# A change to a kernel

A Trainium2 kernel in raw Bass. Each change is traced through the code before it is run; then its result is given, and at the end why.

## The inputs

From the reference program:

~~~python
kernel_name = 'mk_macaron_d1_jaxref_r8_9f1245'
~~~

The reference program's inputs, by name, type and shape:

~~~text
L0_attn_hidden_states: float32 [16, 256, 128]
L0_attn_rel_pos: float32 [1]
L0_attn_Wq: float32 [128, 128]
L0_attn_Wk: float32 [128, 128]
L0_attn_Wv: float32 [128, 128]
L0_attn_Wo: float32 [128, 128]
L0_ffn_router_w: float32 [128, 8]
L0_ffn_router_b: float32 [8]
L0_ffn_W1: float32 [8, 128, 512]
L0_ffn_b1: float32 [8, 512]
L0_ffn_W2: float32 [8, 512, 128]
L0_ffn_b2: float32 [8, 128]
~~~

## The kernel

This version passes the check below. Parts that the changes do not touch are left out, as marked.

~~~python
from contextlib import ExitStack
import concourse.bass as bass
from concourse import mybir
FP32 = mybir.dt.float32
FP32R = mybir.dt.float32r
BF16 = mybir.dt.bfloat16
I32 = mybir.dt.int32
U32 = mybir.dt.uint32
ALU = mybir.AluOpType
ACT = mybir.ActivationFunctionType
AXX = mybir.AxisListType.X
SEQS, SEQ_LEN, D = 16, 256, 128
EXPERTS, FF = 8, 512
HEADS = 8
HEAD_DIM = D // HEADS
EPS = 1e-5
TILE = 128
ROWS = SEQS * SEQ_LEN
ROW_TILES = ROWS // TILE
PAIR = SEQ_LEN // TILE
PAIRS = ROW_TILES // PAIR
TOP_K = 2
PICKS = TOP_K * ROW_TILES
FF_CHUNKS = FF // TILE
SLOT_TILES = PICKS + EXPERTS - 1
EXPERT_STEP = FF + FF_CHUNKS
WEIGHT_LOADS = 2 * EXPERTS + 7
HOT = 8
FAR_BELOW = -3.0e38
AHEAD = 7
NOWHERE = float(1 << 20)
CONST_COLUMNS = {}
# ... lines 33 to 38 left out
CONST_WIDTH = _at
class Step:
    def __init__(self, c, turn=None, unroll=1):
        self.c, self.turn, self.unroll = c, turn, unroll
    @property
    def n(self):
        return self.c if self.turn is None else self.turn * self.unroll + self.c
    def after(self, k):
        return Step(self.c + k, self.turn, self.unroll)
    def within(self, count):
        return self.turn is not None or 0 <= self.c < count
    def slot(self, ring):
        return self.c % ring
    def round(self, ring):
        return self.c // ring if self.turn is None else self.turn * (self.unroll // ring) + self.c // ring
def wait_step(eng, sem, step, per=1):
    if step.turn is None and step.c < 0:
        return
    eng.wait_ge(sem, (step.n + 1) * per)
def wait_slot(eng, sems, step, per=16):
    if step.turn is None and step.c < 0:
        return
    ring = len(sems)
    eng.wait_ge(sems[step.slot(ring)], (step.round(ring) + 1) * per)
def run_steps(eng, count, unroll, lag, lead, body, group=None, tail=0):
    first = unroll + lag
    turns = max(0, (count - lead - tail - first) // unroll)
    for c in range(-lead, first):
        body(Step(c))
    if turns:
        with eng.Fori(0, turns) as turn:
            if group is not None:
                group(Step(first, turn, unroll))
            for c in range(first, first + unroll):
                body(Step(c, turn, unroll))
    for c in range(first + turns * unroll, count + lag):
        body(Step(c))
def build(nc, x_in, router_w, router_b, W1, b1, W2, b2, Wq, Wk, Wv, Wo, consts_in, score_decay_in, out):
    ctx = ExitStack()
    with ctx:
        def sb(name, shape, dt=FP32):
            return ctx.enter_context(nc.sbuf_tensor(name, shape, dt))
        def psum(name, width):
            return ctx.enter_context(nc.psum_tensor(name, [TILE, width], FP32))
        def sem(name):
            return ctx.enter_context(nc.semaphore(name))
        def sems(names, suffix):
            return {n: sem(f"{n}_{suffix}") for n in names.split()}
        def ring(name, count):
            return [sem(f"{name}_{i}") for i in range(count)]
        norm_rows = nc.dram_tensor("norm_rows", (ROWS, D), FP32, kind="Internal").ap()
        pick_rows = nc.dram_tensor("pick_rows", (TOP_K * ROWS, D), FP32, kind="Internal").ap()
        slot_rows = nc.dram_tensor("slot_rows", (SLOT_TILES * TILE, D), FP32, kind="Internal").ap()
# ... lines 92 to 99 left out
        bias_router = sb("bias_router", [TILE, EXPERTS])
        w1 = sb("w1", [D, EXPERTS * EXPERT_STEP])
        w2 = sb("w2", [TILE, EXPERTS * EXPERT_STEP])
        bias2 = sb("bias2", [TILE, EXPERTS * EXPERT_STEP])
        bias1_rows = sb("bias1_rows", [EXPERTS * FF_CHUNKS, TILE])
# ... lines 105 to 118 left out
        def per_expert(name, dt=FP32):
            return sb(name, [TILE, ROW_TILES, EXPERTS], dt)
        best = sb("best", [TILE, TOP_K, ROW_TILES])
        is_best = per_expert("is_best")
        ranked = per_expert("ranked")
# ... lines 124 to 134 left out
        place = per_expert("place")
        place_f = sb("place_f", [TILE, ROW_TILES, TOP_K])
        place_i = sb("place_i", [TILE, PICKS], I32)
        place_part_i = sb("place_part_i", [TILE, 2, PICKS], I32)
# ... lines 139 to 141 left out
        gap_sum = sb("gap_sum", [TILE, ROW_TILES])
        gate = sb("gate", [TILE, TOP_K, ROW_TILES])
        place_high_bf = sb("place_high_bf", [TILE, PICKS], BF16)
        q_or_hot = sb("q_or_hot", [TILE, 2 * HEADS * SEQ_LEN])
# ... lines 146 to 151 left out
        slot_row_f = sb("slot_row_f", [TILE, SLOT_TILES])
        slot_row_sum = sb("slot_row_sum", [TILE, SLOT_TILES])
        slot_row_i = sb("slot_row_i", [TILE, SLOT_TILES], I32)
        spare = sb("spare", [TILE, SLOT_TILES])
        slot_table = sb("slot_table", [TILE, SLOT_TILES + AHEAD, 2], U32)
        past_end = sb("past_end", [TILE, SLOT_TILES, EXPERTS - 1])
        tile_start = sb("tile_start", [TILE, SLOT_TILES])
        tile_expert_f = sb("tile_expert_f", [TILE, SLOT_TILES])
        expert_offset = sb("expert_offset", [TILE, SLOT_TILES], I32)
        row_index = sb("row_index", [TILE, 4 * 2], U32)
        got = sb("got", [TILE, 4, D])
        got_t = sb("got_t", [D, 2, TILE])
        w1_now = sb("w1_now", [D, 2, EXPERT_STEP])
        hidden_t = sb("hidden_t", [TILE, 2, FF])
        result = sb("result", [TILE, 4, D])
        back_index = sb("back_index", [TILE, 2 * PAIR * TOP_K], U32)
        back = sb("back", [TILE, 4, PAIR, TOP_K, D])
        q_blocks = q_or_hot[:, :].rearrange("p (u h i) -> p u h i", u=2, h=HEADS)
        k_t = sb("k_t", [D, 2, SEQ_LEN])
        q_later = sb("q_later", [D, 2, TILE])
        k_first = sb("k_first", [TILE, 2, D])
        V_STEP = TILE + HEAD_DIM
        v_blocks = sb("v_blocks", [TILE, 2, PAIR, HEADS * V_STEP])
        state = sb("state", [D, 2, D])
        weights = sb("weights", [TILE, PAIR, HEADS * TILE])
        o_t = sb("o_t", [D, SEQ_LEN])
        def v_diagonal(u, c):
            return v_blocks[:, u, c, :].rearrange("p (h s) -> p h s", s=V_STEP)[:, :, 0:HEAD_DIM]
        bank01, bank23 = psum("bank01", 1024), psum("bank23", 1024)
        bank4, bank5, bank6, bank7 = (psum(f"bank{i}", 512) for i in range(4, 8))
        ps_scores = [bank01, bank23]
        ps_got_t = [bank01[:, 0:TILE], bank01[:, 512:512 + TILE]]
        ps_hidden_t = [bank4, bank5]
        ps_result = [bank6[:, 0:D], bank7[:, 0:D]]
        consts_loaded, router_loaded, weights_loaded = sem("consts_loaded"), sem("router_loaded"), sem("weights_loaded")
        x_loaded, x_rest_loaded = sem("x_loaded"), sem("x_rest_loaded")
        consts_ready, bias1_ps, bias1_ready = sem("consts_ready"), sem("bias1_ps"), sem("bias1_ready")
        router_zeroed, table_zeroed, v_zeroed = sem("router_zeroed"), sem("table_zeroed"), sem("v_zeroed")
        prep = [sems("stats_done moments_done var_ready inv_ready dev_ready offset_ready norm_ready norm_t_ps "
                     "norm_t_ready "
                     "logits_ps logits_ready", f"prep{f}") for f in range(2)]
        rows_stored = [ring(f"rows_stored_prep{f}", 2) for f in range(2)]
        route = [sems("chain picked ranks_ps gap_ready exp_ready high_ready column_ready base_ready low_ready "
                      "table_ps rows_ready experts_ready", f"route{f}") for f in range(2)]
        expert = [sems("index_copied got_t_ps got_t_ready w1_copied hidden_t_ps hidden_t_ready result_ps "
                       "result_ready", f"ffn{f}") for f in range(2)]
        gathered = [ring(f"gathered_ffn{f}", 4) for f in range(2)]
        result_stored = [ring(f"result_stored_ffn{f}", 4) for f in range(2)]
        back_gathered, back_loaded = ring("back_gathered", 2), ring("back_loaded", 4)
        comb = [sems("index_copied first_added added", f"back{f}") for f in range(2)]
        att = sems("stats_done moments_done var_ready inv_ready dev_ready offset_ready norm_ready norm_t_ps "
                   "norm_t_ready qkv_ps k_ready kv_ready q_later_ready state_ps state_ready scores_ps0 scores_ps1 weights_ready0 "
                   "weights_ready1 o_ps o_ready proj_ps x_ready", "att")
        out_stored = ring("out_stored", 2)
        SCORES_PS = [att["scores_ps0"], att["scores_ps1"]]
        WEIGHTS_READY = [att["weights_ready0"], att["weights_ready1"]]
        def x_pair(step):
            return x[:, bass.ds(step.n * (PAIR * D), PAIR * D)]
        block = ctx.enter_context(nc.Block())
        @block.sync
        def _(sp):
            def rows_of(a, b):
                return x_in[a:b, :, :].rearrange("b (t p) d -> p (b t) d", p=TILE)
            sp.dma_start(x[:, 0:4 * PAIR * D].rearrange("p (t d) -> p t d", d=D), rows_of(0, 4)).then_inc(x_loaded, 16)
            sp.dma_start(x[:, 4 * PAIR * D:].rearrange("p (t d) -> p t d", d=D), rows_of(4, SEQS))\
              .then_inc(x_rest_loaded, 16)
            def store_norm(f, b, which):
                wait_step(sp, prep[f]["norm_ready"], b)
                sp.dma_start(norm_rows.rearrange("(p c) d -> p (c d)", p=TILE)[:, bass.ds(b.n * (PAIR * D), PAIR * D)],
                             norm[:, which, b.slot(2), :]).then_inc(rows_stored[f][b.slot(2)], 16)
            def store_and_load(e):
                b = Step(e.c * 2, e.turn, e.unroll * 2)
                store_norm(0, b, 1)
                sp.dma_start(w1[:, bass.ds(e.n * EXPERT_STEP, FF)], W1[bass.ds(e.n, 1), :, :].rearrange("e p f -> p (e f)"))\
                  .then_inc(weights_loaded, 16)
                store_norm(0, b.after(1), 1)
                sp.dma_start(w2[:, bass.ds(e.n * EXPERT_STEP, FF)].rearrange("p (c d) -> p c d", d=D),
                             W2[bass.ds(e.n, 1), :, :].rearrange("e (c p) d -> p (e c) d", p=TILE))\
                  .then_inc(weights_loaded, 16)
            def store_result(f, j):
                wait_step(sp, expert[f]["result_ready"], j)
                sp.dma_start(slot_rows[bass.ds(j.n * TILE, TILE), :], result[:, j.slot(4), :])\
                  .then_inc(result_stored[f][j.slot(4)], 16)
            def load_back(b):
                wait_step(sp, comb[1]["added"], b.after(-4), PAIR)
                sp.dma_start(back[:, b.slot(4), :, :, :].rearrange("p t k d -> p (t k d)"),
                             pick_rows.rearrange("(p c) d -> p (c d)", p=TILE)
                             [:, bass.ds(b.n * (PAIR * TOP_K * D), PAIR * TOP_K * D)])\
                  .then_inc(back_loaded[b.slot(4)], 16)
            def store_out(b):
                wait_step(sp, comb[1]["added"], b, PAIR)
                sp.dma_start(out[bass.ds(b.n, 1), :, :].rearrange("b (t p) d -> p (b t) d", p=TILE),
                             x_pair(b).rearrange("p (t d) -> p t d", d=D)).then_inc(out_stored[b.slot(2)], 16)
            def last_step(b):
                if b.after(3).within(PAIRS):
                    load_back(b.after(3))
                if b.within(PAIRS):
                    store_out(b)
            run_steps(sp, EXPERTS, 1, 0, 0, store_and_load)
            sp.dma_start(bias1_rows[:, :], b1.rearrange("e (c p) -> (e c) p", p=TILE)).then_inc(weights_loaded, 16)
            sp.dma_start(bias2[:, :].rearrange("p (e f) -> p e f", e=EXPERTS)[:, :, 0:D],
                         b2.rearrange("e d -> (e d)").partition_broadcast(TILE)
                           .rearrange("p (e d) -> p e d", e=EXPERTS)).then_inc(weights_loaded, 16)
            for w, source in ((w_q[:, :], Wq), (w_kv[:, 0:D], Wk), (w_kv[:, D:2 * D], Wv), (w_o[:, :], Wo),
                              (score_decay[:, :], score_decay_in)):
                sp.dma_start(w, source).then_inc(weights_loaded, 16)
            run_steps(sp, SLOT_TILES, 4, 0, 0, lambda j: store_result(0, j))
            run_steps(sp, PAIRS, 2, 0, 0, lambda b: store_norm(1, b, 1))
            for s in range(4):
                sp.wait_ge(result_stored[1][s], len(range(s, SLOT_TILES, 4)) * 16)
            run_steps(sp, PAIRS, 4, 0, 3, last_step)
            for s in range(2):
                sp.wait_ge(out_stored[s], PAIRS // 2 * 16)
        @block.gpsimd
        def _(pool):
            nc.gpsimd.memset(slot_table[:, :, :].rearrange("p j c -> p (j c)"), 0).then_inc(table_zeroed, 1)
            nc.gpsimd.memset(v_blocks[:, :, :, :].rearrange("p a b c -> p (a b c)"), 0.0).then_inc(v_zeroed, 1)
            def copy_row_index(f, j):
                nc.gpsimd.tensor_copy(row_index[:, j.slot(4) * 2:j.slot(4) * 2 + 2],
                                      slot_table[:, bass.ds(j.n, 1), :].rearrange("p a c -> p (a c)"))\
                  .then_inc(expert[f]["index_copied"], 1)
            def gather_tile(f, j):
                n = j.slot(4) * 2
                nc.gpsimd.indirect_dma_start(
                    out=got[:, j.slot(4), :], out_offset=None, in_=norm_rows,
                    in_offset=bass.IndirectOffsetOnAxis(ap=row_index[:, n:n + 1], axis=0))\
                  .then_inc(gathered[f][j.slot(4)], 16)
            def gather_step(j):
                wait_step(pool, expert[0]["index_copied"], j)
                wait_step(pool, expert[0]["got_t_ps"], j.after(-4))
                if j.after(1).within(SLOT_TILES):
                    wait_slot(pool, gathered[0], j.after(1 - 4))
                    copy_row_index(0, j.after(1))
                gather_tile(0, j)
            def gather_scatter_step(j):
                done = j.after(-AHEAD)
                wait_step(pool, expert[1]["index_copied"], j)
                if j.within(SLOT_TILES):
                    wait_step(pool, expert[1]["got_t_ps"], j.after(-4))
                if done.within(SLOT_TILES):
                    wait_step(pool, expert[1]["result_ready"], done)
                if j.after(1).within(SLOT_TILES + AHEAD):
                    if j.after(1 - 4).within(SLOT_TILES):
                        wait_slot(pool, gathered[1], j.after(1 - 4))
                    wait_slot(pool, result_stored[1], done.after(1 - 4))
                    copy_row_index(1, j.after(1))
                if j.within(SLOT_TILES):
                    gather_tile(1, j)
                if done.within(SLOT_TILES):
                    n = j.slot(4) * 2 + 1
                    nc.gpsimd.indirect_dma_start(
                        out=pick_rows, out_offset=bass.IndirectOffsetOnAxis(ap=row_index[:, n:n + 1], axis=0),
                        in_=result[:, done.slot(4), :], in_offset=None, bounds_check=TOP_K * ROWS - 1,
                        oob_is_err=False).then_inc(result_stored[1][done.slot(4)], 16)
            def copy_back_index(b):
                u = b.slot(2)
                nc.gpsimd.tensor_copy(back_index[:, u * 4:u * 4 + 4],
                                      place_i[:, bass.ds(b.n * (PAIR * TOP_K), PAIR * TOP_K)].bitcast(U32))\
                  .then_inc(comb[0]["index_copied"], 1)
            def gather_back(b):
                u = b.slot(2)
                wait_step(pool, comb[0]["index_copied"], b)
                wait_step(pool, comb[0]["added"], b.after(-2), PAIR)
                if b.after(1).within(PAIRS):
                    wait_slot(pool, back_gathered, b.after(1 - 2), 16 * 4)
                    copy_back_index(b.after(1))
                for t in range(PAIR):
                    for k in range(TOP_K):
                        n = u * 4 + t * TOP_K + k
                        nc.gpsimd.indirect_dma_start(
                            out=back[:, u, t, k, :], out_offset=None, in_=slot_rows,
                            in_offset=bass.IndirectOffsetOnAxis(ap=back_index[:, n:n + 1], axis=0))\
                          .then_inc(back_gathered[u], 16)
            def table_and_rows(f):
                pool.wait_ge(route[f]["rows_ready"], 1)
                for s in range(2):
                    pool.wait_ge(rows_stored[f][s], PAIRS // 2 * 16)
            def column_numbers(f):
                def group(g):
                    u = g.slot(2)
                    wait_step(pool, route[f]["high_ready"], g)
                    wait_step(pool, route[f]["table_ps"], g.after(-2))
                    nc.gpsimd.tensor_tensor(high_value[:, u, :, 0, :], high_hot[:, u, :, :],
                                            column_bf[:, bass.ds(g.n * HOT, HOT)].unsqueeze(2)
                                            .to_broadcast([TILE, HOT, SLOT_TILES]), ALU.mult)\
                      .then_inc(route[f]["column_ready"], 1)
                run_steps(pool, PICKS // HOT, 2, 0, 0, group)
            column_numbers(0)
            table_and_rows(0)
            copy_row_index(0, Step(0))
            run_steps(pool, SLOT_TILES, 4, 0, 0, gather_step, tail=1)
            for s in range(4):
                pool.wait_ge(result_stored[0][s], len(range(s, SLOT_TILES, 4)) * 16)
            copy_back_index(Step(0))
            run_steps(pool, PAIRS, 2, 0, 0, gather_back, tail=1)
            column_numbers(1)
            table_and_rows(1)
            copy_row_index(1, Step(0))
            run_steps(pool, SLOT_TILES, 4, 8, 0, lambda j: gather_scatter_step(j)
                      if j.within(SLOT_TILES + AHEAD) else None)
        @block.scalar
        def _(act):
            act.dma_start(consts[:, :], consts_in).then_inc(consts_loaded, 16)
            act.dma_start(w_router[:, 0:EXPERTS], router_w).then_inc(router_loaded, 16)
            act.dma_start(bias_router[:, :], router_b.partition_broadcast(TILE)).then_inc(router_loaded, 16)
            def invert_deviation(s, b, which):
                u = b.slot(2)
                wait_step(act, s["inv_ready"], b)
                nc.scalar.activation(inv_dev[:, which, u, :], inv_var[:, which, u, :], ACT.Sqrt)\
                  .then_inc(s["dev_ready"], 1)
            def normalise(s, b, which, reader, stored=None):
                u = b.slot(2)
                wait_step(act, s["offset_ready"], b)
                wait_step(act, reader, b.after(-2))
                if stored is not None:
                    wait_slot(act, stored, b.after(-2))
                for t in range(PAIR):
                    last = nc.scalar.activation(norm[:, which, u, t * D:(t + 1) * D],
                                                x[:, bass.ds((b.n * PAIR + t) * D, D)], ACT.Identity,
                                                bias=offset_dev[:, which, u, t:t + 1],
                                                scale=inv_dev[:, which, u, t:t + 1])
                last.then_inc(s["norm_ready"], 1)
            def copy_norm_t(s, b, which, ps, readers):
                wait_step(act, s["norm_t_ps"], b)
                wait_step(act, readers, b.after(-2))
                nc.scalar.activation(norm_t[:, which, b.slot(2), :], ps, ACT.Copy)\
                  .then_inc(s["norm_t_ready"], 1)
            def first_prep(b):
                if b.after(1).within(PAIRS):
                    normalise(prep[0], b.after(1), 1, prep[0]["norm_t_ps"], rows_stored[0])
                if b.after(2).within(PAIRS):
                    invert_deviation(prep[0], b.after(2), 1)
                if b.within(PAIRS):
                    copy_norm_t(prep[0], b, 1, (bank6, bank7)[b.slot(2)][:, 0:SEQ_LEN], prep[0]["logits_ps"])
            def exp_gap(f):
                act.wait_ge(route[f]["gap_ready"], 1)
                nc.scalar.activation(gap_exp[:, :], gap[:, :], ACT.Exp).then_inc(route[f]["exp_ready"], 1)
            def pick_bases(f):
                def group(g):
                    u = g.slot(2)
                    wait_step(act, route[f]["high_ready"], g)
                    wait_step(act, route[f]["table_ps"], g.after(-2))
                    nc.scalar.activation(high_value[:, u, :, 1, :], high_hot[:, u, :, :], ACT.Copy,
                                         scale=const["pick_base"]).then_inc(route[f]["base_ready"], 1)
                run_steps(act, PICKS // HOT, 2, 0, 0, group)
            def copy_got_t(f, j):
                wait_step(act, expert[f]["got_t_ps"], j)
                wait_step(act, expert[f]["hidden_t_ps"], j.after(-2))
                nc.scalar.activation(got_t[:, j.slot(2), :], ps_got_t[j.slot(2)], ACT.Copy)\
                  .then_inc(expert[f]["got_t_ready"], 1)
            def relu_tile(f, j):
                u = j.slot(2)
                wait_step(act, expert[f]["hidden_t_ps"], j)
                wait_step(act, expert[f]["result_ps"], j.after(-2))
                for c in range(FF_CHUNKS):
                    last = nc.scalar.activation(hidden_t[:, u, c * TILE:(c + 1) * TILE],
                                                ps_hidden_t[u][:, c * TILE:(c + 1) * TILE], ACT.Relu,
                                                bias=w1_now[:, u, FF + c:FF + c + 1])
                last.then_inc(expert[f]["hidden_t_ready"], 1)
            def expert_step(f, s):
                if s.after(1).within(SLOT_TILES):
                    relu_tile(f, s.after(1))
                if s.after(3).within(SLOT_TILES):
                    copy_got_t(f, s.after(3))
            def copy_queries(b):
                u = b.slot(2)
                wait_step(act, att["qkv_ps"], b)
                wait_step(act, SCORES_PS[1], b.after(-2))
                for h in range(HEADS):
                    nc.scalar.activation(q_blocks[:, u, h, :], bank4[:, 0:SEQ_LEN], ACT.Copy,
                                         scale=const["head_rows"][:, h:h + 1])
                nc.scalar.activation(k_t[:, u, :], bank4[:, SEQ_LEN:2 * SEQ_LEN], ACT.Copy)\
                  .then_inc(att["k_ready"], 1)
            def copy_o(b):
                wait_step(act, att["o_ps"], b)
                wait_step(act, att["proj_ps"], b.after(-1))
                nc.scalar.activation(o_t[:, :], bank7[:, 0:SEQ_LEN], ACT.Copy).then_inc(att["o_ready"], 1)
            def middle(s):
                if s.after(-1).within(PAIRS):
                    invert_deviation(prep[1], s.after(-1), 1)
# ... lines 432 to 453 left out
        def _(dve):
# ... lines 455 to 460 left out
            nc.vector.tensor_copy(before_bf[:, :], const["before"])
# ... lines 462 to 464 left out
            def carry_wait():
                nc.vector.memset(wait_carrier[:, :], 0.0)
# ... lines 467 to 482 left out
            def scale_mean(s, b, which):
                u = b.slot(2)
                wait_step(dve, s["dev_ready"], b)
                wait_step(dve, s["norm_ready"], b.after(-2))
                nc.vector.scalar_tensor_tensor(offset_dev[:, which, u, :], moments[:, which, u, :, 0], -1.0,
                                               inv_dev[:, which, u, :], ALU.mult, ALU.mult)\
                  .then_inc(s["offset_ready"], 1)
            def add_router_bias(s, b, ps):
                wait_step(dve, s["logits_ps"], b)
                nc.vector.tensor_tensor(
                    logits[:, bass.ds(b.n * PAIR, PAIR), :],
                    ps.rearrange("p (t c) -> p t c", t=PAIR)[:, :, 0:EXPERTS],
                    bias_router[:, :].unsqueeze(1).to_broadcast([TILE, PAIR, EXPERTS]), ALU.add)\
                  .then_inc(s["logits_ready"], 1)
            def first_prep(b):
                if b.turn is None and b.c + 2 == 4:
                    dve.wait_ge(x_rest_loaded, 16)
                if b.after(1).within(PAIRS):
                    scale_mean(prep[0], b.after(1), 1)
                if b.after(2).within(PAIRS):
                    take_stats(prep[0], b.after(2), 1)
                if b.after(-1).within(PAIRS):
                    add_router_bias(prep[0], b.after(-1),
                                    (bank6, bank7)[b.after(-1).slot(2)][:, SEQ_LEN:2 * SEQ_LEN])
            def route_rows(f):
                r = route[f]
                done = [0]
                def link(ins):
                    done[0] += 1
                    ins.then_inc(r["chain"], 1)
                    dve.wait_ge(r["chain"], done[0])
                def over_experts(a):
                    return a.unsqueeze(2).to_broadcast([TILE, ROW_TILES, EXPERTS])
# ... lines 516 to 536 left out
                link(nc.vector.tensor_tensor_scan(running[:, :], ones_row[:, :],
                                                  counts[:, :, :].rearrange("p e t -> p (e t)"), 0.0,
                                                  ALU.mult, ALU.add))
                running_e = running[:, :].rearrange("p (e t) -> p e t", e=EXPERTS)
                nc.vector.tensor_copy(total[:, 1:EXPERTS + 1], running_e[:, :, ROW_TILES - 1])
                link(nc.vector.tensor_tensor(counts[:, :, :], running_e, counts[:, :, :], ALU.subtract))
                link(nc.vector.scalar_tensor_tensor(padded_i[:, :], total[:, 1:EXPERTS + 1], float(TILE - 1),
                                                    total[:, 0:EXPERTS], ALU.add, ALU.subtract))
                link(nc.vector.tensor_scalar(padded_i[:, :], padded_i[:, :], -TILE, None, ALU.bitwise_and))
                link(nc.vector.tensor_copy(padded_f[:, :], padded_i[:, :]))
                link(nc.vector.tensor_tensor_scan(ends[:, 1:EXPERTS + 1], ones_row[:, 0:EXPERTS], padded_f[:, :],
                                                  0.0, ALU.mult, ALU.add))
                link(nc.vector.tensor_tensor(shift[:, :], ends[:, 0:EXPERTS], total[:, 0:EXPERTS], ALU.subtract))
                link(nc.vector.tensor_tensor(counts[:, :, :], counts[:, :, :],
                                             shift[:, :].unsqueeze(2).to_broadcast([TILE, EXPERTS, ROW_TILES]),
                                             ALU.add))
                link(nc.vector.tensor_tensor(place[:, :, :],
                                             bank4[:, 0:256].rearrange("p (t e) -> p t e", e=EXPERTS),
                                             counts[:, :, :].rearrange("p e t -> p t e"), ALU.add))
                for k in range(TOP_K):
                    link(nc.vector.tensor_tensor(ranked[:, :, :], pick[k][:, :, :], place[:, :, :], ALU.mult))
                    link(nc.vector.tensor_reduce(place_f[:, :, k], ranked[:, :, :], AXX, ALU.add))
                link(nc.vector.tensor_copy(place_i[:, :], place_f[:, :, :].rearrange("p t k -> p (t k)")))
                nc.vector.tensor_scalar(place_part_i[:, 0, :], place_i[:, :], TILE - 1, None, ALU.bitwise_and)
# ... lines 561 to 564 left out
                def hot_group(g):
                    u = g.slot(2)
                    wait_step(dve, r["table_ps"], g.after(-2))
                    nc.vector.tensor_tensor(high_hot[:, u, :, :],
                                            column_bf[:, 0:SLOT_TILES].unsqueeze(1).to_broadcast([TILE, HOT, SLOT_TILES]),
                                            place_high_bf[:, bass.ds(g.n * HOT, HOT)].unsqueeze(2)
                                            .to_broadcast([TILE, HOT, SLOT_TILES]), ALU.is_equal)\
                      .then_inc(r["high_ready"], 1)
                    for i in range(HOT):
                        last = nc.vector.tensor_scalar(low_hot[:, u, i, :], column_bf[:, :],
                                                       place_low[:, bass.ds(g.n * HOT + i, 1)], None, ALU.is_equal)
                    last.then_inc(r["low_ready"], 1)
                run_steps(dve, PICKS // HOT, 2, 0, 0, hot_group)
                dve.wait_ge(table_zeroed, 1)
                dve.wait_ge(r["table_ps"], PICKS // HOT)
                link(nc.vector.tensor_copy(slot_row_f[:, :], bank5[:, 0:SLOT_TILES]))
                link(nc.vector.tensor_tensor(slot_row_sum[:, :], slot_row_f[:, :],
                                             bank5[:, SLOT_TILES:2 * SLOT_TILES], ALU.add))
                link(nc.vector.tensor_scalar(slot_row_i[:, :], slot_row_sum[:, :], -float(PICKS), 0.0, ALU.add,
                                             ALU.max))
                if f == 1:
                    link(nc.vector.tensor_scalar(spare[:, :], slot_row_sum[:, :], 0.0, NOWHERE, ALU.is_equal,
                                                 ALU.mult))
                    nc.vector.scalar_tensor_tensor(slot_table[:, AHEAD:, 1], slot_row_sum[:, :], -float(PICKS), spare[:, :],
                                                   ALU.add, ALU.add)
                nc.vector.tensor_scalar(slot_table[:, 0:SLOT_TILES, 0].bitcast(I32), slot_row_i[:, :],
                                        TOP_K.bit_length() - 1, None, ALU.logical_shift_right).then_inc(r["rows_ready"], 1)
                link(nc.vector.tensor_tensor(
                    past_end[:, :, :], tile_start[:, :].unsqueeze(2).to_broadcast([TILE, SLOT_TILES, EXPERTS - 1]),
                    ends[:, 1:EXPERTS].unsqueeze(1).to_broadcast([TILE, SLOT_TILES, EXPERTS - 1]), ALU.is_ge))
                link(nc.vector.tensor_reduce(tile_expert_f[:, :], past_end[:, :, :], AXX, ALU.add))
                nc.vector.tensor_scalar(expert_offset[:, :], tile_expert_f[:, :], float(EXPERT_STEP), None, ALU.mult)\
                  .then_inc(r["experts_ready"], 1)
                dve.wait_ge(r["exp_ready"], 1)
                link(nc.vector.tensor_scalar(gap_sum[:, :], gap_exp[:, :], 2.0, 2.0, ALU.mult, ALU.add))
                link(nc.vector.reciprocal(gate[:, 0, :], gap_sum[:, :]))
                link(nc.vector.tensor_tensor(gate[:, 1, :], gate[:, 0, :], gap_exp[:, :], ALU.mult))
            offsets = {}
            def load_offsets(first, count):
                _, values = nc.values_load_multi_w_load_instructions(
                    expert_offset[0:1, bass.ds(first.n, count)], engines=[mybir.EngineType.DVE], min_val=0,
                    max_val=(EXPERTS - 1) * EXPERT_STEP,
                    skip_runtime_bounds_check_because="a sum of EXPERTS - 1 comparisons times EXPERT_STEP")
                for i in range(count):
                    offsets[first.turn is None, first.c + i] = values[i]
            def offset(j):
                key = (j.turn is None, j.c)
                if key not in offsets:
                    load_offsets(j, 1)
                return offsets[key]
            def copy_w1(f, j):
                at = offset(j)
                wait_step(dve, expert[f]["hidden_t_ready"], j.after(-2))
                nc.vector.tensor_copy(w1_now[:, j.slot(2), :], w1[:, bass.ds(at, EXPERT_STEP)])\
                  .then_inc(expert[f]["w1_copied"], 1)
            def add_bias2(f, j):
                at = offset(j)
                wait_step(dve, expert[f]["result_ps"], j)
                wait_slot(dve, result_stored[f], j.after(-4))
                nc.vector.tensor_tensor(result[:, j.slot(4), :], ps_result[j.slot(2)], bias2[:, bass.ds(at, D)],
                                        ALU.add).then_inc(expert[f]["result_ready"], 1)
            def expert_step(f, s):
                if s.within(SLOT_TILES):
                    add_bias2(f, s)
                if s.after(3).within(SLOT_TILES):
                    copy_w1(f, s.after(3))
            def run_experts(f):
                offsets.clear()
                run_steps(dve, SLOT_TILES, 4, 0, 3, lambda s: expert_step(f, s),
                          group=lambda first: load_offsets(first, 7))
            def add_pick(f, k, b):
                u = b.slot(2) if f == 0 else b.slot(4)
                if k:
                    wait_step(dve, comb[f]["first_added"], b, PAIR)
                elif f == 0:
                    wait_slot(dve, back_gathered, b, 16 * 4)
                else:
                    wait_slot(dve, back_loaded, b)
                for t in range(PAIR):
                    row = x[:, bass.ds((b.n * PAIR + t) * D, D)]
                    nc.vector.scalar_tensor_tensor(row, back[:, u, t, k, :],
                                                   gate[:, k, bass.ds(b.n * PAIR + t, 1)], row, ALU.mult, ALU.add)\
                      .then_inc(comb[f]["added" if k else "first_added"], 1)
            def last_adds(s):
                if s.after(1).within(PAIRS):
                    add_pick(1, 0, s.after(1))
                if s.within(PAIRS):
                    add_pick(1, 1, s)
            def weigh_scores(b, c):
                wait_step(dve, SCORES_PS[c], b)
                wait_step(dve, att["o_ps"], b.after(-1))
                nc.vector.tensor_tensor(weights[:, c, :], ps_scores[c][:, :], score_decay[:, :], ALU.mult)\
                  .then_inc(WEIGHTS_READY[c], 1)
            def copy_keys_values(b):
                u = b.slot(2)
                wait_step(dve, att["qkv_ps"], b)
                wait_step(dve, att["o_ps"], b.after(-2))
                nc.vector.tensor_tensor(k_first[:, u, :], bank5[:, 0:D], const["key_decay"], ALU.mult)
                for c in range(PAIR):
                    last = nc.vector.tensor_copy(v_diagonal(u, c), bank5[:, D * (1 + c):D * (2 + c)]
                                                 .rearrange("p (h e) -> p h e", h=HEADS))
                last.then_inc(att["kv_ready"], 1)
            def decay_queries(b):
                wait_step(dve, att["k_ready"], b)
                nc.vector.tensor_tensor(q_later[:, b.slot(2), :], bank4[:, TILE:SEQ_LEN], const["query_decay"],
                                        ALU.mult).then_inc(att["q_later_ready"], 1)
            def mask_state(b):
                wait_step(dve, att["state_ps"], b)
                nc.vector.tensor_tensor(state[:, b.slot(2), :], bank5[:, 3 * D:4 * D], const["same_head"], ALU.mult)\
                  .then_inc(att["state_ready"], 1)
            def add_projection(b):
                wait_step(dve, att["proj_ps"], b)
                nc.vector.tensor_tensor(x_pair(b), x_pair(b), bank7[:, SEQ_LEN:2 * SEQ_LEN], ALU.add)\
                  .then_inc(att["x_ready"], 1)
            def middle(s):
                if s.within(PAIRS):
                    weigh_scores(s, 1)
                if s.after(2).within(PAIRS):
                    add_pick(0, 0, s.after(2))
                    add_pick(0, 1, s.after(2))
                    wait_step(dve, comb[0]["added"], s.after(2), PAIR)
                    take_stats(att, s.after(2), 0)
                if s.after(-1).within(PAIRS):
# ... lines 688 to 701 left out
                    wait_step(dve, att["x_ready"], s)
                    take_stats(prep[1], s, 1)
            dve.wait_ge(x_loaded, 16)
            run_steps(dve, PAIRS, 4, 1, 2, first_prep)
            dve.wait_ge(prep[0]["logits_ready"], PAIRS)
            route_rows(0)
            dve.wait_ge(route[0]["experts_ready"], 1)
            dve.wait_ge(weights_loaded, 16 * WEIGHT_LOADS)
            dve.wait_ge(bias1_ps, 1)
            nc.vector.tensor_copy(w1[:, :].rearrange("p (e f) -> p e f", e=EXPERTS)[:, :, FF:EXPERT_STEP],
                                  bank6[:, 0:EXPERTS * FF_CHUNKS].rearrange("p (e c) -> p e c", e=EXPERTS))\
              .then_inc(bias1_ready, 1)
            dve.wait_ge(bias1_ready, 1)
            dve.wait_ge(v_zeroed, 1)
            run_experts(0)
            run_steps(dve, PAIRS, 2, 2, 2, middle)
            dve.wait_ge(prep[1]["logits_ready"], PAIRS)
            route_rows(1)
            dve.wait_ge(route[1]["experts_ready"], 1)
            run_experts(1)
            run_steps(dve, PAIRS, 4, 0, 1, last_adds)
        @block.tensor
        def _(pe):
            identity = const["identity"]
            def transpose_norm(s, b, which, ps):
                wait_step(pe, s["norm_ready"], b)
                for t in range(PAIR):
                    last = nc.tensor.transpose(ps[:, t * TILE:(t + 1) * TILE],
                                               norm[:, which, b.slot(2), t * D:(t + 1) * D], identity)
                last.then_inc(s["norm_t_ps"], 1)
            def router(s, b, ps):
                wait_step(pe, s["norm_t_ready"], b)
                for t in range(PAIR):
                    last = nc.tensor.matmul(ps[:, t * TILE:(t + 1) * TILE],
                                            norm_t[:, 1, b.slot(2), t * TILE:(t + 1) * TILE], w_router[:, :],
                                            start=True, stop=True)
                last.then_inc(s["logits_ps"], 1)
            def first_prep(s):
                b = s.after(1)
                if b.within(PAIRS):
                    wait_step(pe, prep[0]["logits_ready"], b.after(-2))
                    transpose_norm(prep[0], b, 1, (bank6, bank7)[b.slot(2)][:, 0:SEQ_LEN])
                if s.within(PAIRS):
                    router(prep[0], s, (bank6, bank7)[s.slot(2)][:, SEQ_LEN:2 * SEQ_LEN])
            def route_rows(f):
                r = route[f]
                pe.wait_ge(r["picked"], 1)
                flat = picked_bf[:, :, :].rearrange("p t e -> p (t e)")
                nc.tensor.matmul(bank4[:, 0:256], before_bf[:, :], flat, start=True, stop=True)
                nc.tensor.matmul(bank4[:, 256:512], ones_bf[:, :], flat, start=True, stop=True)\
                  .then_inc(r["ranks_ps"], 1)
                def table_group(g):
                    u = g.slot(2)
                    wait_step(pe, r["low_ready"], g)
                    wait_step(pe, r["column_ready"], g)
                    wait_step(pe, r["base_ready"], g)
                    for i in range(HOT):
                        last = nc.tensor.matmul(bank5[:, 0:2 * SLOT_TILES], low_hot[:, u, i, :],
                                                high_value[:, u, i, :, :],
                                                start=g.turn is None and g.c == 0 and i == 0,
                                                stop=g.turn is None and g.c == PICKS // HOT - 1 and i == HOT - 1)
                    last.then_inc(r["table_ps"], 1)
                run_steps(pe, PICKS // HOT, 2, 0, 0, table_group, tail=2)
            offsets = {}
            def load_offsets(first, count):
                _, values = nc.values_load_multi_w_load_instructions(
                    expert_offset[0:1, bass.ds(first.n, count)], engines=[mybir.EngineType.PE], min_val=0,
                    max_val=(EXPERTS - 1) * EXPERT_STEP,
                    skip_runtime_bounds_check_because="a sum of EXPERTS - 1 comparisons times EXPERT_STEP")
                for i in range(count):
                    offsets[first.turn is None, first.c + i] = values[i]
            def offset(j):
                key = (j.turn is None, j.c)
                if key not in offsets:
                    load_offsets(j, 1)
                return offsets[key]
            def transpose_got(f, j):
                wait_slot(pe, gathered[f], j)
                wait_step(pe, expert[f]["got_t_ready"], j.after(-2))
                nc.tensor.transpose(ps_got_t[j.slot(2)], got[:, j.slot(4), :], identity)\
                  .then_inc(expert[f]["got_t_ps"], 1)
            def first_product(f, j):
                u = j.slot(2)
                wait_step(pe, expert[f]["got_t_ready"], j)
                wait_step(pe, expert[f]["w1_copied"], j)
                wait_step(pe, expert[f]["hidden_t_ready"], j.after(-2))
                for c in range(FF_CHUNKS):
                    last = nc.tensor.matmul(ps_hidden_t[u][:, c * TILE:(c + 1) * TILE],
                                            w1_now[:, u, c * TILE:(c + 1) * TILE], got_t[:, u, :],
                                            start=True, stop=True)
                last.then_inc(expert[f]["hidden_t_ps"], 1)
            def second_product(f, j):
                at, u = offset(j), j.slot(2)
                wait_step(pe, expert[f]["hidden_t_ready"], j)
                wait_step(pe, expert[f]["result_ready"], j.after(-2))
                for c in range(FF_CHUNKS):
                    last = nc.tensor.matmul(ps_result[u], hidden_t[:, u, c * TILE:(c + 1) * TILE],
                                            w2[:, bass.ds(at + c * D, D)], start=c == 0, stop=c == FF_CHUNKS - 1)
                last.then_inc(expert[f]["result_ps"], 1)
            def expert_step(f, s):
                if s.after(1).within(SLOT_TILES):
                    first_product(f, s.after(1))
                if s.within(SLOT_TILES):
                    second_product(f, s)
                if s.after(3).within(SLOT_TILES):
                    transpose_got(f, s.after(3))
            def run_experts(f):
                pe.wait_ge(route[f]["experts_ready"], 1)
                offsets.clear()
                run_steps(pe, SLOT_TILES, 4, 0, 3, lambda s: expert_step(f, s),
                          group=lambda first: load_offsets(first, 4))
            def project(b):
                u = b.slot(2)
                wait_step(pe, att["norm_t_ready"], b)
                wait_step(pe, att["state_ready"], b.after(-1))
                xt = norm_t[:, 0, u, :]
                nc.tensor.matmul(bank4[:, 0:SEQ_LEN], w_q[:, :], xt, start=True, stop=True)
                nc.tensor.matmul(bank4[:, SEQ_LEN:2 * SEQ_LEN], w_kv[:, 0:D], xt, start=True, stop=True)
                nc.tensor.matmul(bank5[:, 0:2 * D], xt[:, 0:TILE], w_kv[:, :], start=True, stop=True)
                nc.tensor.matmul(bank5[:, 2 * D:3 * D], xt[:, TILE:SEQ_LEN], w_kv[:, D:2 * D], start=True, stop=True)\
                  .then_inc(att["qkv_ps"], 1)
            def make_state(b):
                u = b.slot(2)
                wait_step(pe, att["kv_ready"], b)
                nc.tensor.matmul(bank5[:, 3 * D:4 * D], k_first[:, u, :], v_diagonal(u, 0), start=True, stop=True)\
                  .then_inc(att["state_ps"], 1)
            def score(b, c, g):
                u = b.slot(2)
                if g == 0:
                    wait_step(pe, att["k_ready"], b)
                    wait_step(pe, WEIGHTS_READY[c], b.after(-1))
                last = nc.tensor.matmul(ps_scores[c][:, g * 512:(g + 1) * 512],
                                        k_t[:, u, c * TILE:(c + 1) * TILE],
                                        q_blocks[:, u, g * 4:(g + 1) * 4, c * TILE:(c + 1) * TILE],
                                        start=True, stop=True)
                if g == 1:
                    last.then_inc(SCORES_PS[c], 1)
# ... lines 839 to 854 left out
            def project_out(b):
                wait_step(pe, att["o_ready"], b)
                for c in range(PAIR):
                    last = nc.tensor.matmul(bank7[:, SEQ_LEN + c * D:SEQ_LEN + (c + 1) * D],
                                            o_t[:, c * TILE:(c + 1) * TILE], w_o[:, :], start=True, stop=True)
                last.then_inc(att["proj_ps"], 1)
            def middle(s):
                if s.after(1).within(PAIRS):
                    project(s.after(1))
# ... lines 864 to 920 left out
def kernel(L0_attn_hidden_states, L0_attn_rel_pos, L0_attn_Wq, L0_attn_Wk, L0_attn_Wv, L0_attn_Wo,
# ... lines 922 to 934 left out
    ins = [nc.dram_tensor(n, a.shape, mybir.dt.from_np(a.dtype), kind="ExternalInput").ap()
           for n, a in arrays.items()]
    out = nc.dram_tensor("out_rows", (SEQS, SEQ_LEN, D), FP32, kind="ExternalOutput").ap()
# ... lines 938 to 940 left out
~~~

## The check

Each version is built for the chip and then run in the instruction-level simulator with its race detector on. The run must end, and the outputs must be finite and agree with the reference within bounds. A version can fail by a data race, a semaphore race, a deadlock, NaN or inf, wrong values, a read of memory that it has not written, or a refusal by the build. The simulator fills memory that was never written with NaN and refuses most reads of bytes that still belong to an earlier tile.

## Change 1, to the kernel above

~~~diff
--- before.py
+++ after.py
@@ -164,8 +164,13 @@
         w1_now = sb("w1_now", [D, 2, EXPERT_STEP])
         hidden_t = sb("hidden_t", [TILE, 2, FF])
         result = sb("result", [TILE, 4, D])
-        back_index = sb("back_index", [TILE, 2 * PAIR * TOP_K], U32)
+        back_index = sb("back_index", [TILE, 4 * PAIR * TOP_K], U32)
         back = sb("back", [TILE, 4, PAIR, TOP_K, D])
+        def last_back(b, count):
+            width = PAIR * TOP_K * D
+            half = (w1, w2)[b // (PAIRS // 2)]
+            b %= PAIRS // 2
+            return half[:, b * width:(b + count) * width]
         q_blocks = q_or_hot[:, :].rearrange("p (u h i) -> p u h i", u=2, h=HEADS)
         k_t = sb("k_t", [D, 2, SEQ_LEN])
         q_later = sb("q_later", [D, 2, TILE])
@@ -197,12 +202,12 @@
                        "result_ready", f"ffn{f}") for f in range(2)]
         gathered = [ring(f"gathered_ffn{f}", 4) for f in range(2)]
         result_stored = [ring(f"result_stored_ffn{f}", 4) for f in range(2)]
-        back_gathered, back_loaded = ring("back_gathered", 2), ring("back_loaded", 4)
+        back_gathered, back_loaded = ring("back_gathered", 4), ring("back_loaded", PAIRS // 2)
         comb = [sems("index_copied first_added added", f"back{f}") for f in range(2)]
         att = sems("stats_done moments_done var_ready inv_ready dev_ready offset_ready norm_ready norm_t_ps "
                    "norm_t_ready qkv_ps k_ready kv_ready q_later_ready state_ps state_ready scores_ps0 scores_ps1 weights_ready0 "
                    "weights_ready1 o_ps o_ready proj_ps x_ready", "att")
-        out_stored = ring("out_stored", 2)
+        out_stored = sem("out_stored")
         SCORES_PS = [att["scores_ps0"], att["scores_ps1"]]
         WEIGHTS_READY = [att["weights_ready0"], att["weights_ready1"]]
         def x_pair(step):
@@ -232,21 +237,15 @@
                 wait_step(sp, expert[f]["result_ready"], j)
                 sp.dma_start(slot_rows[bass.ds(j.n * TILE, TILE), :], result[:, j.slot(4), :])\
                   .then_inc(result_stored[f][j.slot(4)], 16)
-            def load_back(b):
-                wait_step(sp, comb[1]["added"], b.after(-4), PAIR)
-                sp.dma_start(back[:, b.slot(4), :, :, :].rearrange("p t k d -> p (t k d)"),
-                             pick_rows.rearrange("(p c) d -> p (c d)", p=TILE)
-                             [:, bass.ds(b.n * (PAIR * TOP_K * D), PAIR * TOP_K * D)])\
-                  .then_inc(back_loaded[b.slot(4)], 16)
-            def store_out(b):
-                wait_step(sp, comb[1]["added"], b, PAIR)
-                sp.dma_start(out[bass.ds(b.n, 1), :, :].rearrange("b (t p) d -> p (b t) d", p=TILE),
-                             x_pair(b).rearrange("p (t d) -> p t d", d=D)).then_inc(out_stored[b.slot(2)], 16)
-            def last_step(b):
-                if b.after(3).within(PAIRS):
-                    load_back(b.after(3))
-                if b.within(PAIRS):
-                    store_out(b)
+            def load_back(i):
+                width = 2 * PAIR * TOP_K * D
+                sp.dma_start(last_back(2 * i, 2), pick_rows.rearrange("(p c) d -> p (c d)", p=TILE)
+                             [:, i * width:(i + 1) * width]).then_inc(back_loaded[i], 16)
+            def store_out(i):
+                sp.wait_ge(comb[1]["added"], (2 * i + 2) * PAIR)
+                sp.dma_start(out[2 * i:2 * i + 2, :, :].rearrange("b (t p) d -> p (b t) d", p=TILE),
+                             x[:, 2 * i * PAIR * D:(2 * i + 2) * PAIR * D].rearrange("p (t d) -> p t d", d=D))\
+                  .then_inc(out_stored, 16)
             run_steps(sp, EXPERTS, 1, 0, 0, store_and_load)
             sp.dma_start(bias1_rows[:, :], b1.rearrange("e (c p) -> (e c) p", p=TILE)).then_inc(weights_loaded, 16)
             sp.dma_start(bias2[:, :].rearrange("p (e f) -> p e f", e=EXPERTS)[:, :, 0:D],
@@ -259,9 +258,11 @@
             run_steps(sp, PAIRS, 2, 0, 0, lambda b: store_norm(1, b, 1))
             for s in range(4):
                 sp.wait_ge(result_stored[1][s], len(range(s, SLOT_TILES, 4)) * 16)
-            run_steps(sp, PAIRS, 4, 0, 3, last_step)
-            for s in range(2):
-                sp.wait_ge(out_stored[s], PAIRS // 2 * 16)
+            for i in range(PAIRS // 2):
+                load_back(i)
+            for i in range(PAIRS // 2):
+                store_out(i)
+            sp.wait_ge(out_stored, PAIRS // 2 * 16)
         @block.gpsimd
         def _(pool):
             nc.gpsimd.memset(slot_table[:, :, :].rearrange("p j c -> p (j c)"), 0).then_inc(table_zeroed, 1)
@@ -304,16 +305,16 @@
                         in_=result[:, done.slot(4), :], in_offset=None, bounds_check=TOP_K * ROWS - 1,
                         oob_is_err=False).then_inc(result_stored[1][done.slot(4)], 16)
             def copy_back_index(b):
-                u = b.slot(2)
+                u = b.slot(4)
                 nc.gpsimd.tensor_copy(back_index[:, u * 4:u * 4 + 4],
                                       place_i[:, bass.ds(b.n * (PAIR * TOP_K), PAIR * TOP_K)].bitcast(U32))\
                   .then_inc(comb[0]["index_copied"], 1)
             def gather_back(b):
-                u = b.slot(2)
+                u = b.slot(4)
                 wait_step(pool, comb[0]["index_copied"], b)
-                wait_step(pool, comb[0]["added"], b.after(-2), PAIR)
+                wait_step(pool, comb[0]["added"], b.after(-4), PAIR)
                 if b.after(1).within(PAIRS):
-                    wait_slot(pool, back_gathered, b.after(1 - 2), 16 * 4)
+                    wait_slot(pool, back_gathered, b.after(1 - 4), 16 * 4)
                     copy_back_index(b.after(1))
                 for t in range(PAIR):
                     for k in range(TOP_K):
@@ -343,7 +344,7 @@
             for s in range(4):
                 pool.wait_ge(result_stored[0][s], len(range(s, SLOT_TILES, 4)) * 16)
             copy_back_index(Step(0))
-            run_steps(pool, PAIRS, 2, 0, 0, gather_back, tail=1)
+            run_steps(pool, PAIRS, 4, 0, 0, gather_back, tail=1)
             column_numbers(1)
             table_and_rows(1)
             copy_row_index(1, Step(0))
@@ -633,17 +634,20 @@
                 run_steps(dve, SLOT_TILES, 4, 0, 3, lambda s: expert_step(f, s),
                           group=lambda first: load_offsets(first, 7))
             def add_pick(f, k, b):
-                u = b.slot(2) if f == 0 else b.slot(4)
                 if k:
                     wait_step(dve, comb[f]["first_added"], b, PAIR)
                 elif f == 0:
                     wait_slot(dve, back_gathered, b, 16 * 4)
-                else:
-                    wait_slot(dve, back_loaded, b)
+                elif b.c % 2 == 0:
+                    dve.wait_ge(back_loaded[b.c // 2], 16)
                 for t in range(PAIR):
                     row = x[:, bass.ds((b.n * PAIR + t) * D, D)]
-                    nc.vector.scalar_tensor_tensor(row, back[:, u, t, k, :],
-                                                   gate[:, k, bass.ds(b.n * PAIR + t, 1)], row, ALU.mult, ALU.add)\
+                    if f == 0:
+                        got_back = back[:, b.slot(4), t, k, :]
+                    else:
+                        got_back = last_back(b.c, 1)[:, (t * TOP_K + k) * D:(t * TOP_K + k + 1) * D]
+                    nc.vector.scalar_tensor_tensor(row, got_back, gate[:, k, bass.ds(b.n * PAIR + t, 1)], row,
+                                                   ALU.mult, ALU.add)\
                       .then_inc(comb[f]["added" if k else "first_added"], 1)
             def last_adds(s):
                 if s.after(1).within(PAIRS):
@@ -719,7 +723,8 @@
             route_rows(1)
             dve.wait_ge(route[1]["experts_ready"], 1)
             run_experts(1)
-            run_steps(dve, PAIRS, 4, 0, 1, last_adds)
+            for b in range(-1, PAIRS):
+                last_adds(Step(b))
         @block.tensor
         def _(pe):
             identity = const["identity"]
~~~

### Trace

1. Hunks in order.
 - `back_index` grows from 8 to 16 U32 columns. `last_back` views `w1` and `w2`.
 - `back_gathered` goes from 2 to 4 semaphores, `back_loaded` from 4 to 8, and `out_stored` from 2 to 1.
 - SP: `load_back` and `store_out` now move two pairs each. The loads lose their wait on `added`, and `last_step` is gone.
 - SP tail: 8 loads, 8 stores, one final wait.
 - Pool: `copy_back_index` and `gather_back` use `slot(4)`, with distances -4 and 1-4.
 - Pool: the `gather_back` loop goes from unroll 2 to unroll 4.
 - DVE: `add_pick` reads `back[:, b.slot(4), ...]` for f=0 and `last_back` for f=1. The f=0 wait uses the 4-ring.
 - DVE: the last adds are unrolled as Python steps -1..15.

2. Do the `last_back` bounds hold? EXPERT_STEP is 516, so `w1` and `w2` have 8*516 = 4128 columns. The width is 2*2*128 = 512. `load_back(3)` gives b=6, columns 3072..4096 of `w1`. `load_back(4)` gives b=8, taken to 0 in `w2`. `load_back(7)` ends at 4096. The source is 8192 columns per partition, and i=7 ends at 8192. Both sides are [128, 1024]. The layout (t*TOP_K+k)*D equals the old `back` layout, so the bounds and the layout agree.

3. Are the weights still being read when SP overwrites them? SP first waits for every `result_stored[1][s]` (18, 18, 18, 17 times 16). Each scatter follows `wait_step(pool, expert[1]["result_ready"], done)`. `result_ready` follows `result_ps`, which comes after the `w2` matmuls. Those follow `hidden_t_ready`, then `hidden_t_ps`, and `first_product` waited for `w1_copied`. Every `w1` and `w2` read therefore precedes the loads. The removed `added` wait protected `back` slots that this stage no longer uses.

4. f=1 adds. Step -1 runs `add_pick(1,0,0)`, which waits for `back_loaded[0]` ≥ 16. Step 0 runs pair 1 with k=0, an odd pair covered by the previous wait because load 0 carries pairs 0 and 1. Pair 2 waits on `back_loaded[1]`, and pair 14 on `back_loaded[7]`. The k=1 add waits for `first_added` ≥ (b+1)*2. Each semaphore has one DMA, so 16 means all landed, as the Trainium skill's DMA page requires. This is sound.

5. Stores. `store_out(0)` waits for `added` ≥ 4, the end of pair 1. `store_out(7)` waits for ≥ 32, the end of pair 15. `out_stored` is awaited only at 8*16 = 128, the total of all eight, so no partial count can pass it. The printed semaphores total about 135, below the 256 on the core, of which some are reserved.

6. Pool loop, `run_steps(pool, PAIRS, 4, 0, 0, gather_back, tail=1)`: first = 4, turns = (16-1-4)//4 = 2. Static 0..3, loop c = 4..7 for two turns (n = 4..11), static 12..15.
 - n=3 waits for `back_gathered[0]` ≥ 64 before it copies the index of pair 4 into slot 0.
 - n=10 (turn 1, c=6) writes `back` slot 2, and `added` must be ≥ (6+1)*2 = 14.
 - Its look-back step has c=3, slot 3, round 1+0 = 1, giving ≥ 128, which is pair 7's completion.
 The Pool arithmetic is right because the unroll is a multiple of the ring. Index columns u*4..u*4+4 end at 16.

7. DVE consumer of the same ring. Does its loop also have an unroll that is a multiple of 4? The call is `run_steps(dve, PAIRS, 2, 2, 2, middle)`, untouched by the diff. The body calls `add_pick(0, 0, s.after(2))` and `add_pick(0, 1, s.after(2))`. first = 2+2 = 4 and turns = (16-2-0-4)//2 = 5. Static s = -2..3 covers pairs 0..5 with slots 0,1,2,3,0,1, all correct. The loop has c = 4, 5, so the picks have c = 6, 7.

8. Inside the loop, `slot` returns `self.c % ring`, that is 6%4 = 2 and 7%4 = 3 in every turn. `round` returns `self.turn * (self.unroll // ring) + self.c // ring`. 2//4 = 0, so this is 1 in every turn.
 - Turn 0: pairs 6 and 7 wait for `back_gathered[2]` and `[3]` ≥ 128 and read slots 2 and 3. Correct.
 - Turn 1: pairs 8 and 9 make the same waits, already met, and again read slots 2 and 3. Pool put pair 8 in slot 0 and pair 9 in slot 1.
 - Turn 4: pairs 14 and 15 repeat the same waits, with no check that round 3 has landed.
 The row and gate indices use `b.n` and advance correctly, so the wrong rows are added into x.

9. Is the stray read of slot 2 for pair 8 ordered with gather 10? Gather 10 is released once `added` reaches 14, meaning pair 6's adds have finished. Pair 8's reads on DVE come a turn later, so that value does not cover them. In the other direction, DVE waits only for `back_gathered[2]` ≥ 128. The value after gather 10 would be 192, so nothing makes the read follow the DMA write. Neither `first_added` nor `added` closes it, since DVE itself increments both. The indirect DMA write of `back[:, 2, ...]` and the DVE read of the same bytes are unordered on every schedule. Slot 3 has the same conflict between gather 11 and pair 9.

10. Might this hang first? The loop's waits at 128 are met by gathers 6 and 7. Those need only `added` ≥ 6 and ≥ 8, which the static steps reach. `added` keeps growing by 2 per pair, so Pool is always released. No cycle appears. The left-out part of `middle` cannot alter the slot computed in `add_pick`.

11. Weighing. Two faults share one cause: a ring of 4 consumed in a loop of unroll 2. Wrong values follow from pair 8 on, but would show only when outputs are compared. The unordered DMA write and DVE read of `back` slots 2 and 3 is met during the run, in the attention stage, with the race detector on. The w1/w2 reuse, the f=1 waits and the stores hold. The forecast is a data race on `back`, with wrong values as the second candidate.

Verdict before the run: it fails with a data race (chance of passing: 2 in 100).

### Result

The version failed with a data race.

~~~text
RaceCondition: Single-core race (core 0)
READ(back) without proper synchronization with prior op WRITE(back) that updates back_gathered_2 to 144, but this READ only waited on back_gathered_2 >= 128. The prior op is SDMA packets on SWDGE queue 0 (qPoolDynamic) engines 0,1,2,3,4,5,6,7,8,9,10,11,12,13,14,15 (#111 on engine 0).
Prior Instruction I-554 :  PL DMACopy out=[dt.float32@back_set+1024:[[2048, 128], [1, 128]]] in=[dt.float32@slot_rows_set:[[128, 9088], [1, 128]], dt.uint32@back_index_set+8:[[16, 128], [1, 1]], R[Pool_last_index_552]] queue=qPoolDynamic mode=Copy oob_is_err=True cce_op=AluOpType.bypass single_packet=False ant_dge_precooked=False  update:S[back_gathered_2]+=16
Current Instruction I-2927 : DVE TensorScalarPtr out=[dt.float32@x_rows_set:R[DVE_tmp_2925][[4096, 128], [1, 128]]] in=[dt.float32@back_set+1024:[[2048, 128], [1, 128]], dt.float32@gate_set:R[DVE_tmp_2930][[64, 128], [1, 1]], dt.float32@x_rows_set:R[DVE_tmp_2925][[4096, 128], [1, 128]]] op0=AluOpType.mult reverse0=False op1=AluOpType.add reverse1=False apply_transpose=False is_tensor_scalar_addr=False is_scalar_tensor_tensor=True is_tensor_tensor_scan=False negate_second_output=False  update:S[first_added_back0]++1
~~~

## Trying a fix

Steps 8 and 9 found it: `back_set+1024` is slot 2, 144 is 128 plus gather 10's first 16, and I-2927 has only the loop-constant 128. The DVE `middle` loop must advance by a multiple of the new 4-ring, so its unroll of 2 is the line to mend.

~~~diff
--- before.py
+++ after.py
@@ -719,5 +719,5 @@
             dve.wait_ge(v_zeroed, 1)
             run_experts(0)
-            run_steps(dve, PAIRS, 2, 2, 2, middle)
+            run_steps(dve, PAIRS, 4, 2, 2, middle)
             dve.wait_ge(prep[1]["logits_ready"], PAIRS)
             route_rows(1)
~~~

With unroll 4, `first` is 6 and `turns` is 2. Static steps pick pairs 0 to 7; loop steps c=6..9 pick 8 to 15, with slots 0 to 3 and rounds 2 and 3. The tail steps 14 to 17 pick none. The order of DVE work stays the same, and gather n waits only for the adds of pair n-4 and for Pool's own earlier copies and gathers, so no new wait cycle arises. The risks are more offset registers in the larger body and an unseen assumption in left-out `middle` lines; both look small. Chance of passing: 88 in 100.

The patched version passed the check.

The run confirms that unroll 4 removes the reported race and that the outputs agree with the reference, though the patched version was not run on a chip. The patch cures the fault: slot and wait count now follow the pair. It keeps the ring of 4 and the rest of the change. What it gives up is a compact loop body, now four steps long. Writing `middle` as Python steps, as the change does for `last_adds`, would by the code also give each pair its own slot and count; that was not run. The run does not show how many registers the loop takes.

## Why change 1 failed

The rule comes from `Step` in the code: inside a loop of more than one turn, `slot` and `round` follow the pair only when the step's unroll is a multiple of the ring. In the kernel before the change, unroll 2 with `b.slot(2)` met it.

A chip would be harmed too. By the code the wrong slot is read for pairs 8, 9, 12 and 13, and the Trainium skill's DMA page gives only the full completion count as proof that data landed.

The trace in hindsight. Steps 8 and 9 decided it and hold: the first gives the fixed slots and the constant wait, the second the unordered gather.

Step 11 is too broad in "Wrong values follow from pair 8 on", if it is read as every later pair: only pairs 8, 9, 12 and 13 name a wrong slot, while 10, 11, 14 and 15 name the right one without a sufficient wait. The wrong-slot fault was not run to a comparison, and the patched version does not have it.

The pass bears out the simulator side of steps 2 to 5 (`last_back`, the `w1`/`w2` reuse, the stores).

To carry over. When a change deepens a buffer or semaphore ring indexed by `slot` and `round`, check every `run_steps` loop that reaches it, producer and consumer, including loops the diff leaves alone: where the loop takes more than one turn, the unroll that its `Step` carries must be a multiple of the new ring. That need not be the unroll given to `run_steps`: `store_and_load` doubles it when it makes its pair step.
